# A change to a kernel

A Trainium2 kernel in raw Bass. Each change is traced through the code before it is run; then its result is given, and at the end why.

## The inputs

From the reference program:

~~~python
kernel_name = 'mk_flamingo_gated_d1_seqx_r2_0bf9e9'
~~~

The reference program's inputs, by name, type and shape:

~~~text
x: float32 [16, 256, 1024]
ctx_512: float32 [16, 256, 256]
g_xattn: float32 [1]
g_ffn: float32 [1]
L0_ffn_w_cls: float32 [64, 1024]
L0_ffn_bias: float32 [64]
L0_ffn_w_gate_up: float32 [32, 1024, 1024]
L0_ffn_w_down: float32 [32, 512, 1024]
~~~

## The kernel

This version passes the check below. Parts that the changes do not touch are left out, as marked.

~~~python
from contextlib import ExitStack
import concourse.bass as bass
from concourse import mybir
F32 = mybir.dt.float32
F16 = mybir.dt.float16
I32 = mybir.dt.int32
U32 = mybir.dt.uint32
ALU = mybir.AluOpType
ACT = mybir.ActivationFunctionType
AXX = mybir.AxisListType.X
P = 128
D = 32
G = 4
KV = 8
NH = G * KV
S = 256
T2 = S // P
H = NH * D
KB = H // P
NROUTED = 32
NALL = 64
TOPK = 8
CAP = 512
CT = CAP // P
# ... lines 25 to 29 left out
XS_SCALE = 64.0
C_SCALE = 16.0
W_SCALE = 256.0
A_SCALE = 32.0
M_SCALE = 32768.0
VW = 2 * D
# ... lines 36 to 41 left out
Y_BANK = (4, 0, 2, 4)
FREE = 2
Y_FREE = 8
class Tally:
    def __init__(self, engine, sem, base=0):
        self.engine, self.sem, self.base, self.n = engine, sem, base, 0
    def add(self, instruction):
# ... lines 49 to 51 left out
    def wait(self, value=None):
# ... lines 53 to 55 left out
def gated_block_kernel(nc, x, ctx_512, g_xattn, g_ffn, w_cls, bias, w_gate_up, w_down, out, nb=16, ne=NROUTED):
    ntok = nb * S
    x_v = x.rearrange("b (t p) h -> b p t h", p=P)
    c_v = ctx_512.rearrange("b (t p) h -> b p t h", p=P)
    o_v = out.rearrange("b (t p) h -> b p t h", p=P)
# ... lines 61 to 69 stand in the diff
        stack = [whole]
        def sb(name, shape, dt=F32):
            return stack[-1].enter_context(nc.sbuf_tensor(name, shape, dt))
        def sem(name):
# ... lines 74 to 79 stand in the diff
        stack.append(first)
        x1 = sb("x1", [P, T2, H])
        xq = sb("xq", [P, T2, H])
        qf = sb("qf", [P, 2, 2, S])
        qh = sb("qh", [P, 2, 4, S], F16)
        ql = sb("ql", [P, 2, 4, S], F16)
        cx = sb("cx", [P, T2, KV, D])
        kd = sb("kd", [P, T2, KV, 96], F16)
        qs = sb("qs", [98, 2, NH, S], F16)
        ks = sb("ks", [98, 2, KV, S], F16)
        prob = sb("prob", [P, 8, G * S])
        xr = sb("xr", [P, T2, H])
        xn = sb("xn", [P, T2, H])
        vf = sb("vf", [P, 2, T2, KV, VW])
        ot = sb("ot", [P, 2, G // 2, S])
        mx = sb("mx", [P, T2, NH])
        mpair = sb("mpair", [P, 2, T2, 2, NH // 2], F16)
# ... lines 97 to 105 stand in the diff
        rstd = sb("rstd", [P, 2, T2])
        nmr = sb("nmr", [P, 2, T2])
        half = sb("half", [P, T2])
        recip = sb("recip", [P, T2, G])
        gates = sb("gates", [P, 2])
        tgate = sb("tgate", [P, 2])
# ... lines 112 to 118 stand in the diff
        slot0 = sb("slot0", [P, NROUTED])
        token = sb("token", [P, T2, TOPK])
        lg = sb("lg", [P, T2, NALL])
        lmax = sb("lmax", [P, T2])
        lneg = sb("lneg", [P, T2])
        lexp = sb("lexp", [P, T2, NALL])
        lsum = sb("lsum", [P, T2])
        lrec = sb("lrec", [P, T2])
        score = sb("score", [P, T2, NALL])
        biased = sb("biased", [P, T2, NALL])
# ... lines 129 to 131 left out
        left = sb("left", [P, T2, NALL])
        mask = sb("mask", [P, T2, NALL], F16)
        wsel = sb("wsel", [P, T2, NALL])
# ... lines 135 to 143 left out
        pick = sb("pick", [P, 2, T2, TOPK, NROUTED])
        picked = sb("picked", [P, 2, T2 * TOPK])
# ... lines 146 to 159 stand in the diff
        sg = sb("sg", [P, 2, CAP])
        a32 = sb("a32", [P, 2, CAP])
        apair = sb("apair", [P, 2, FB, CAP], F16)
        ys = sb("ys", [P, CT, H])
        ps_s = psum[:, 0:2, :]
        ps_t = psum[:, 2:4, :]
        ps_v = psum[:, 4, :].rearrange("p (u s) -> p u s", u=G // 2)
        ps_o = psum[:, 6, :].rearrange("p (t g d) -> p t g d", t=T2, g=G)
        X_BANK = (5, 7)
# ... lines 169 to 180 stand in the diff
        slots_in = [sem("slots_in0"), sem("slots_in1")]
        gslots_in = [sem("gslots_in0"), sem("gslots_in1")]
        xg_clear = sem("xg_clear")
        gathered = sem("gathered")
        first_in = [sem(f"first_in{c}") for c in range(CT)]
# ... lines 186 to 190 left out
        setup_dve = sem("setup_dve")
        setup_act = sem("setup_act")
        wc_t = sem("wc_t")
# ... lines 194 to 202 left out
        x_free = [sem("x_free0"), sem("x_free1")]
# ... lines 204 to 206 left out
        t_full, t_free = sem("t_full"), sem("t_free")
        v_full, v_free = sem("v_full"), sem("v_free")
# ... lines 209 to 215 stand in the diff
        stage1 = sem("stage1")
        wgu_hi, wgu_lo = sem("wgu_hi"), sem("wgu_lo")
        wdn_hi, wdn_lo = sem("wdn_hi"), sem("wdn_lo")
        gt_full, gt_free = sem("gt_full"), sem("gt_free")
# ... lines 220 to 223 left out
        def on(b, lag):
            return not isinstance(b, int) or 0 <= b + lag < nb
        def at_step(b, n):
            return isinstance(b, int) and b == n
        def fills_of(step):
            lag = {"K": 1, "Q": 2, "M": 1, "X": -2, "L": -2, "C": -2}
# ... lines 230 to 246 left out
        def x_bank(name, b):
            n = nth_fill(b, name) if isinstance(b, int) else nth_fill(2, name)
            return n % 2
# ... lines 250 to 255 left out
        def step_r(b, name):
            return b + 1 if name == "X0" else b + 2
# ... lines 258 to 286 left out
        def _(sp):
            sp.dma_start(gates[:, 0:1], g_xattn.rearrange("(a b) -> a b", a=1).to_broadcast([P, 1])).then_inc(small_in, 16)
            sp.dma_start(gates[:, 1:2], g_ffn.rearrange("(a b) -> a b", a=1).to_broadcast([P, 1])).then_inc(small_in, 16)
            sp.dma_start(bias_b[:], bias.rearrange("(a b) -> a b", a=1).to_broadcast([P, NALL])).then_inc(small_in, 16)
            sp.dma_start(wcraw, w_cls).then_inc(small_in, 16)
# ... lines 292 to 313 left out
            def maxima_rows(b, par, hf):
                fs = step_p(b, f"M{hf}")
                sp.wait_ge(x_free[x_bank(f"M{hf}", fs)], before(f"M{hf}", fs) + 1)
                hs = hf * NH // 2
                for part in range(2):
                    sp.dma_start(qs[96 + part:97 + part, par, hs:hs + NH // 2, :],
                                 mrow[16 * part:16 * part + 16, hf, :]).then_inc(mrow_in[hf], 16)
            def load_r(b):
                if not is_first(b):
                    sp.wait_ge(x2_ready, b)
                sp.dma_start(xr[:], x_v[b]).then_inc(xr_in, 16)
# ... lines 325 to 333 stand in the diff
                if on(b, 0):
                    maxima_rows(b, par, 1)
# ... lines 336 to 345 left out
                if on(b, 3):
                    load_c(b + 3)
# ... lines 348 to 354 stand in the diff
                    for i in range(4):
                        weights(0, i)
                if at_step(b, nb):
                    sp.wait_ge(t_full, 32 * nb)
                    for i in range(4, CHUNKS):
                        weights(0, i)
            def weights(e, i):
# ... lines 362 to 366 left out
                if i < FB:
                    for h in range(2):
                        sp.dma_start(wraw[:, i, h * HALF:(h + 1) * HALF].rearrange("p (k f) -> p k f", k=KB),
# ... lines 370 to 374 left out
            def get_slots(e, par):
                if not (isinstance(e, int) and e < 2):
                    sp.wait_ge(added, 16 * CT * (e - 1))
# ... lines 378 to 380 left out
            loops(sp, step)
            for half_out in lists_out:
# ... lines 383 to 389 stand in the diff
                elif not (isinstance(e, int) and e < 2):
                    sp.wait_ge(gathered, 16 * CT * (e - 2))
# ... lines 392 to 395 left out
            def step2(e, par, last):
                if is_first(e):
                    first_wait(sp)
                if not last:
# ... lines 400 to 403 left out
                if not last:
# ... lines 405 to 408 left out
            sp.wait_ge(added, 16 * CT * ne)
        @block.gpsimd
        def _(pool):
# ... lines 412 to 417 left out
            pool.memset(ident[:], 0.0).then_inc(consts, 1)
# ... lines 419 to 441 left out
            def carry_wait(n):
                pool.wait_ge(pool_order, n0 + n)
                pool.tensor_tensor(spare[:, 2:3], spare[:, 3:4], spare[:, 3:4], ALU.mult).then_inc(pool_order, 1)
            def power(which, n):
                pool.wait_ge(var_ready, n)
                pool.tensor_tensor(rstd[:, which], veps[:, which], half[:], ALU.pow).then_inc(rstd_ready, 1)
# ... lines 448 to 451 left out
            def low_q(b, k):
                taken, n = q_taken(b, f"Q{k}")
                pool.wait_ge(taken, n)
                pool.tensor_tensor(ql[:, k // 2, 2 * (k % 2):2 * (k % 2) + 2], qf[:, k % 2],
                                   qh[:, k // 2, 2 * (k % 2):2 * (k % 2) + 2], ALU.subtract).then_inc(qlo_ready, 1)
# ... lines 457 to 474 left out
            def step(b, par):
                for kv in range(KV):
# ... lines 477 to 485 left out
                    if kv == 3 and at_step(b, nb):
                        scatter(b - 3, 1 - par, 10, T2 * TOPK)
                    elif kv >= 3 and on(b, -3) and not at_step(b, nb):
                        if kv > 3 and not early(b):
                            paced(b, kv, kv if on(b, -4) else kv - 3)
                        if at_step(b, nb - 1) or early(b):
# ... lines 492 to 501 left out
            for half_out in lists_out:
# ... lines 503 to 509 stand in the diff
            def gather(e, par):
                pool.wait_ge(gslots_in[par], 8 * e + 16 if par == 0 else 8 * (e + 1))
                if not is_first(e):
                    pool.wait_ge(gt_full, 8 * e)
# ... lines 514 to 520 stand in the diff
                pool.wait_ge(slots_in[par], 8 * e + 16 if par == 0 else 8 * (e + 1))
                if not is_first(e):
                    pool.wait_ge(added, 16 * CT * e)
                for i, c in enumerate(BLOCK_ORDER):
                    pool.wait_ge(y_free, 8 * e + 2 * (i + 1) + Y_FREE)
                    carry_wait((CT + 1) * e + i + 3 - (max(0, e + 3 - ne) if isinstance(e, int) else 0))
                    pool.indirect_dma_start(
                        out=o_rows, out_offset=bass.IndirectOffsetOnAxis(ap=slots[:, par, c, 0:1].bitcast(U32), axis=0),
                        in_=ys[:, c, :], in_offset=None, bounds_check=ntok - 1, oob_is_err=False,
                        compute_op=ALU.add).then_inc(added, 16)
            def step2(e, par, last):
                if not isinstance(e, int) or e + 2 < ne:
                    gather(e + 2, par)
                add(e, par, last)
# ... lines 535 to 537 left out
            pool.wait_ge(added, 16 * CT * ne)
        @block.scalar
# ... lines 540 to 546 stand in the diff
                    act.wait_ge(nmr_ready, nth_norm1(b))
                    if not is_first(b):
                        act.wait_ge(x_full, of_q(b - 1, "Q3"))
                act.activation(xq[:, t], x1[:, t], ACT.Identity, scale=rstd[:, 0, t:t + 1],
                               bias=nmr[:, 0, t:t + 1]).then_inc(xq_ready, 1)
            def hi_k(b):
# ... lines 553 to 555 left out
                for c in (0, 2):
                    act.activation(kd[:, :, :, c * D:(c + 1) * D], cx[:], ACT.Copy, scale=C_SCALE).then_inc(khi_ready, 1)
            def hi_x(b, t):
                if t == 0:
# ... lines 560 to 569 stand in the diff
                act.activation(ks[0:96, par, 4 * u:4 * u + 4, :].rearrange("p k s -> p (k s)"), ps_x16[x][0:96, :],
                               ACT.Copy).then_inc(x_free[x], 1)
            def q_stack(b, k):
# ... lines 573 to 577 left out
                x = x_bank(f"Q{k}", b - 2)
                rows = ps_x[x].rearrange("p (k s) -> p k s", k=2)
                act.activation(qh[:, k // 2, 2 * (k % 2):2 * (k % 2) + 2], rows, ACT.Copy)
                act.activation(qf[:, k % 2], rows, ACT.Copy).then_inc(x_free[x], 1)
            def m_rows(b, hf):
# ... lines 583 to 585 left out
                x = x_bank(f"M{hf}", step_p(b, f"M{hf}"))
                act.activation(mrow[:, hf, :], ps_x16[x][0:32, 0:S], ACT.Copy).then_inc(x_free[x], 1)
# ... lines 588 to 600 stand in the diff
                    act.wait_ge(v_full, 8 * b + kv - 3)
                for pr in range(2):
                    act.wait_ge(t_full, 32 * b + 4 * kv + 2 * tt + pr + 1)
                    act.activation(prob[:, u, 512 * pr:512 * pr + 512], ps_t[:, pr], ACT.Exp,
                                   scale=1.0 / (XS_SCALE * C_SCALE * float(D) ** 0.5)).then_inc(t_free, 1)
            def take_heads(b, kv):
# ... lines 607 to 610 left out
                act.activation(ot[:, kv % 2], ps_v, ACT.Copy).then_inc(v_free, 1)
            def gu_hi(e, j, h):
# ... lines 613 to 616 left out
                act.activation(wgu[:, j % 2, h, 0], wraw[:, j, h * HALF:(h + 1) * HALF], ACT.Copy,
                               scale=W_SCALE).then_inc(wgu_hi, 1)
            def dn_hi(e, n2):
                act.wait_ge(w_in[FB + n2], 32 * (e + 1))
                if not is_first(e):
                    act.wait_ge(y_full, 8 * e)
                act.activation(wdn[:, n2, 0], wraw[:, FB + n2], ACT.Copy, scale=W_SCALE).then_inc(wdn_hi, 1)
# ... lines 624 to 660 left out
            act.wait_ge(lexp_ready, 2 * nb)
            act.activation(tgate[:, 0:1], tgate[:, 1:2], ACT.Copy).then_inc(stage1, 1)
            act.wait_ge(stage1, 4)
            act.activation(tgate[:, 0:1], tgate[:, 1:2], ACT.Copy).then_inc(y_free, Y_FREE)
            def silu(e, j):
                n = FB * e + j
                act.wait_ge(gu_full, 2 * n + 1)
                act.wait_ge(a32_ready, n - 1 + FREE)
                act.activation(sg[:, j % 2], ps_gu[:, j % 2, 0], ACT.Silu, scale=1.0 / (XS_SCALE * W_SCALE)).then_inc(sg_ready, 1)
            def act_hi(e, j):
                n = FB * e + j
                act.wait_ge(a32_ready, n + 1 + FREE)
                if not is_first(e) and j == 0:
                    act.wait_ge(y_full, 8 * e)
                act.activation(apair[:, 0, j], a32[:, j % 2], ACT.Copy).then_inc(ahi_ready, 1)
            def y_out(e, par, i, n2):
                c = BLOCK_ORDER[i]
                act.wait_ge(y_full, 8 * e + 2 * i + n2 + 1)
                if not is_first(e) and i == 0 and n2 == 0:
# ... lines 680 to 685 stand in the diff
                    for h in range(2):
                        if h == 1:
# ... lines 688 to 690 left out
                        elif not last:
                            gu_hi(e + 1, j - 2, h)
                    if j < 2:
                        dn_hi(e, j)
# ... lines 695 to 701 stand in the diff
            setup = Tally(dve, dve_order)
# ... lines 703 to 718 stand in the diff
                for t in range(T2):
                    for c in range(2):
                        tally.add(dve.bn_stats(stats[:, which, t, c], src[:, t, 512 * c:512 * c + 512]))
                tally.wait()
                carry_wait(tally)
                for t in range(T2):
                    tally.add(dve.bn_aggr(mv[:, which, t], stats[:, which, t]))
                tally.wait()
                scale = XS_SCALE ** -2
                dve.tensor_scalar(veps[:, which], mv[:, which, :, 1], scale, LN_EPS * scale, ALU.mult, ALU.add).then_inc(var_ready, 1)
            def norm_shift(which, n):
                dve.wait_ge(rstd_ready, n)
                dve.scalar_tensor_tensor(out=nmr[:, which], in0=mv[:, which, :, 0], scalar=-1.0, in1=rstd[:, which],
                                         op0=ALU.mult, op1=ALU.mult).then_inc(nmr_ready, 1)
# ... lines 733 to 735 left out
            def low_k(b):
                dve.wait_ge(khi_ready, 2 * b + 2)
                dve.scalar_tensor_tensor(out=kd[:, :, :, D:2 * D].rearrange("p t k d -> p (t k) d"),
                                         in0=cx[:].rearrange("p t k d -> p (t k) d"), scalar=C_SCALE,
                                         in1=kd[:, :, :, 0:D].rearrange("p t k d -> p (t k) d"),
                                         op0=ALU.mult, op1=ALU.subtract).then_inc(kd_ready, 1)
            def maxima(b, kv, t):
                for pr in range(2):
# ... lines 744 to 748 left out
                    dve.tensor_reduce(mx[:, t, h:h + 5:4], ps_s[:, pr].rearrange("p (h s) -> p h s", h=2),
                                      AXX, ALU.max).then_inc(s_free, 1)
            def max_pairs(b, hf, tally):
# ... lines 752 to 755 left out
                link(dve.tensor_scalar(mpair[:, hf, :, 0, :], src, -1.0 / M_SCALE, None, ALU.mult), tally)
                dve.scalar_tensor_tensor(out=mpair[:, hf, :, 1, :], in0=src, scalar=-1.0 / M_SCALE,
                                         in1=mpair[:, hf, :, 0, :], op0=ALU.mult, op1=ALU.subtract).then_inc(mpair_ready, 1)
            def heads_out(b, kv, tally):
                dve.wait_ge(o_full, 8 * b + kv + 1)
                link(dve.reciprocal(recip[:], ps_o[:, :, :, D]), tally)
                dve.tensor_tensor(at[:, :, G * kv:G * kv + G, :], ps_o[:, :, :, 0:D],
                                  recip[:].unsqueeze(3).to_broadcast([P, T2, G, D]), ALU.mult).then_inc(o_free, 1)
            def residual(b, tally):
                dve.wait_ge(xr_in, 16 * (b + 1))
# ... lines 766 to 791 stand in the diff
                link(dve.reciprocal(lrec[:], lsum[:]), tally)
                link(dve.tensor_tensor(score[:], lexp[:], bc(lrec[:].unsqueeze(2), [P, T2, NALL]), ALU.mult), tally)
                link(dve.tensor_tensor(biased[:], score[:], bc(bias_b[:].unsqueeze(1), [P, T2, NALL]), ALU.add), tally)
                carry_wait(tally)
                for t in range(T2):
                    tally.add(dve.max(top[:, t], biased[:, t]))
                tally.wait()
                carry_wait(tally)
                for t in range(T2):
                    tally.add(dve.max_index(topi[:, t], top[:, t], biased[:, t]))
                    tally.add(dve.match_replace(left[:, t], top[:, t], biased[:, t], -1e30))
                tally.wait()
                dve.tensor_tensor(mask[:], left[:], biased[:], ALU.not_equal).then_inc(mask_ready, 1)
                tally.add(dve.tensor_copy(topf[:], topi[:]))
# ... lines 806 to 823 left out
            def positions(b, tally):
                x = x_bank("C", step_r(b, "C"))
                dve.wait_ge(x_full, of_r(b, "C"))
                px = ps_x[x][:, 0:3 * NROUTED].rearrange("p (t e) -> p t e", t=3)
                link(dve.tensor_tensor(pos[:], px[:, 0:2], bc(carry[:].unsqueeze(1), [P, T2, NROUTED]), ALU.add), tally)
                dve.tensor_tensor(carry[:], px[:, 2], carry[:], ALU.add).then_inc(x_free[x], 1)
# ... lines 830 to 837 left out
            def entries_b(b, par, tally):
# ... lines 839 to 845 left out
                dve.tensor_scalar(token[:], token[:], float(S), None, ALU.add).then_inc(entry_ready, 1)
# ... lines 847 to 855 left out
            def gu_lo(e, j, h):
                dve.wait_ge(wgu_hi, 2 * FB * e + 2 * j + h + 1)
                dve.scalar_tensor_tensor(out=wgu[:, j % 2, h, 1], in0=wraw[:, j, h * HALF:(h + 1) * HALF], scalar=W_SCALE,
                                         in1=wgu[:, j % 2, h, 0], op0=ALU.mult, op1=ALU.subtract).then_inc(wgu_lo, 1)
            def dn_lo(e, n2):
                dve.wait_ge(wdn_hi, 2 * e + n2 + 1)
                dve.scalar_tensor_tensor(out=wdn[:, n2, 1], in0=wraw[:, FB + n2], scalar=W_SCALE, in1=wdn[:, n2, 0],
                                         op0=ALU.mult, op1=ALU.subtract).then_inc(wdn_lo, 1)
            def step(b, par):
# ... lines 865 to 870 left out
                for kv in range(KV):
# ... lines 872 to 877 left out
                        entries_a(b - 3, tally)
                    if kv == 3 and on(b, -1):
# ... lines 880 to 887 stand in the diff
                    if kv >= 3 and on(b, 0):
                        heads_out(b, kv - 3, tally)
# ... lines 890 to 898 left out
                        max_pairs(b + 1, 0, tally)
                    if kv == 4 and on(b, 2):
# ... lines 901 to 908 stand in the diff
                        router_w(b - 2, tally)
                    if kv >= 4 and at_step(b, nb + 2):
                        gu_lo(0, (kv - 4) // 2, kv % 2)
                    if kv == 0 and at_step(b, nb + 1):
                        dve.wait_ge(v_full, 8 * nb)
                        dve.memset(xg[:], 0.0).then_inc(xg_clear, 1)
                tally.close(own(b))
            loops(dve, step, mybir.EngineType.DVE)
            dve.wait_ge(x_free[x_bank("C", nb + 1)], before("C", nb + 1) + 1)
            dve.tensor_copy(filled[:], carry[0:1, :]).then_inc(filled_set, 1)
            dve.memset(spare[:, 4:5], 0.0).then_inc(stage1, 1)
            dve.memset(spare[:, 0:1], 0.0).then_inc(a32_ready, FREE)
# ... lines 921 to 930 stand in the diff
                dve.wait_ge(sg_ready, n + 1)
                if not (isinstance(n, int) and n < 2):
                    dve.wait_ge(alo_ready, n - 1)
                dve.scalar_tensor_tensor(out=a32[:, j % 2], in0=ps_gu[:, j % 2, 1],
                                         scalar=A_SCALE / (XS_SCALE * W_SCALE), in1=sg[:, j % 2],
                                         op0=ALU.mult, op1=ALU.mult).then_inc(a32_ready, 1)
            def act_lo(e, j):
                n = FB * e + j
                dve.wait_ge(ahi_ready, n + 1)
                dve.tensor_tensor(apair[:, 1, j], a32[:, j % 2], apair[:, 0, j], ALU.subtract).then_inc(alo_ready, 1)
            def step2(e, par, last):
                for j in range(FB):
                    gate_up(e, j)
                    for h in range(2):
# ... lines 945 to 948 left out
                        elif not last:
# ... lines 950 to 952 left out
                if not last:
# ... lines 954 to 957 left out
            loops2(dve, step2)
# ... lines 959 to 973 stand in the diff
                    pe.wait_ge(x_free[x_bank(name, b)], n)
                return ps_x16[x_bank(name, b)]
            def k_transpose(b, u):
                pe.wait_ge(kd_ready, b + 1)
                px = take_bank(f"K{u}", b - 1)
                for k in range(4):
                    for t in range(T2):
                        mm = pe.transpose(px[0:96, k * S + t * P:k * S + (t + 1) * P], kd[:, t, 4 * u + k, 0:96], ident[:])
                mm.then_inc(x_full, 1)
            def q_transpose(b, k):
                if k == 0:
                    pe.wait_ge(xq_ready, 2 * (b + 1))
                take_bank(f"Q{k}", b - 2)
                px = ps_x[x_bank(f"Q{k}", b - 2)]
                for i in range(2):
                    for t in range(T2):
                        mm = pe.transpose(px[:, (2 * i + t) * P:(2 * i + t + 1) * P],
                                          xq[:, t, (2 * k + i) * P:(2 * k + i + 1) * P], identf[:])
                mm.then_inc(x_full, 1)
            def m_transpose(b, hf):
                pe.wait_ge(mpair_ready, 2 * b + hf + 1)
                px = take_bank(f"M{hf}", step_p(b, f"M{hf}"))
                for t in range(T2):
                    mm = pe.transpose(px[0:32, t * P:(t + 1) * P], mpair[:, hf, t].rearrange("p a h -> p (a h)"), ident[:])
                mm.then_inc(x_full, 1)
            def scores(b, par, kv, t):
                if kv % 4 == 0 and t == 0:
                    u = kv // 4
                    pe.wait_ge(q_in[u], 192 * (b + 1))
                    pe.wait_ge(x_free[x_bank(f"K{u}", b - 1)], before(f"K{u}", b - 1) + 1)
                for pr in range(2):
# ... lines 1005 to 1007 left out
                    for i in range(2):
                        h = head(kv, 2 * pr + i)
                        mm = pe.matmul(ps_s[:, pr, i * S:(i + 1) * S], qs[0:96, par, h, t * P:(t + 1) * P],
                                       ks[0:96, par, kv, :], start=True, stop=True)
                    mm.then_inc(s_full, 1)
# ... lines 1013 to 1022 left out
            def values(b, par, kv, u):
# ... lines 1024 to 1030 left out
                for tt in range(2):
                    for i in range(2):
                        g = 2 * u + i
                        mm = pe.matmul(ps_v[VW * i:VW * (i + 1), u, :], vf[:, par, tt, kv, :],
                                       prob[:, (2 * kv + tt) % 8, g * S:(g + 1) * S], start=(tt == 0), stop=(tt == 1))
                if u == 1:
                    mm.then_inc(v_full, 1)
            def o_transpose(b, kv):
# ... lines 1039 to 1042 left out
                for t in range(T2):
                    for u in range(G // 2):
                        mm = pe.transpose(ps_o[:, t, 2 * u:2 * u + 2, :].rearrange("p g d -> p (g d)"),
                                          ot[:, kv % 2, u, t * P:(t + 1) * P], identf[:])
# ... lines 1047 to 1056 stand in the diff
                    pe.wait_ge(x_free[x_bank(name, b + 2)], before(name, b + 2) + 1)
# ... lines 1058 to 1068 stand in the diff
                take_bank("C", b + 2)
                px = ps_x[x_bank("C", b + 2)]
                m0, m1 = mask[:, 0, 0:NROUTED], mask[:, 1, 0:NROUTED]
                n = NROUTED
                pe.matmul(px[:, 0:n], tri[:], m0, start=True, stop=True)
                pe.matmul(px[:, n:2 * n], ones[:], m0, start=True, stop=False)
                pe.matmul(px[:, n:2 * n], tri[:], m1, start=False, stop=True)
                pe.matmul(px[:, 2 * n:3 * n], ones[:], m0, start=True, stop=False)
                pe.matmul(px[:, 2 * n:3 * n], ones[:], m1, start=False, stop=True).then_inc(x_full, 1)
# ... lines 1078 to 1118 left out
                        x_transpose(b - 1, 0)
            loops(pe, step, mybir.EngineType.PE)
# ... lines 1121 to 1134 stand in the diff
                pe.wait_ge(gt_free, 8 * e + 2 * nt + FREE)
                pe.wait_ge(a32_ready, n - 1 + FREE)
                pe.wait_ge(y_free, 8 * e - 4 + 2 * s + Y_FREE)
                for h in range(2):
                    pe.wait_ge(wgu_lo, 2 * n + h + 1)
                    w = wgu[:, s, h].rearrange("p a (k f) -> p a k f", k=KB)
                    for k in range(KB):
                        for a, c in TERMS:
                            mm = pe.matmul(ps_gu[:, s, h, 0:nt * P], w[:, a, k, :], xgt[:, c, k, 0:nt * P],
                                           start=(k == 0 and (a, c) == (0, 0)), stop=(k == KB - 1 and a == 1))
                    mm.then_inc(gu_full, 1)
            def down_part(c, n2, k):
                i = BLOCK_ORDER.index(c)
                w = wdn[:, n2].rearrange("p a (k h) -> p a k h", k=FB)
                for a, o in ((0, 0), (1, 0), (0, 1)):
                    mm = pe.matmul(psum[:, Y_BANK[i] + n2, :], apair[:, o, k, c * P:(c + 1) * P], w[:, a, k, :],
                                   start=(k == 0 and (a, o) == (0, 0)), stop=(k == FB - 1 and o == 1))
                return mm
            def down(e, c, skipped):
# ... lines 1154 to 1156 left out
                if i > 0:
                    pe.wait_ge(a32_ready, FB * e + FB - 2 + i + FREE)
                for ks in (range(FB - 1), range(FB - 1, FB)):
                    for n2 in range(2):
                        if FB - 1 in ks:
                            pe.wait_ge(alo_ready, FB * e + FB)
                        elif i == 0:
                            pe.wait_ge(y_free, 8 * e + n2 - 1 + Y_FREE)
                        for k in ks:
                            mm = down_part(c, n2, k)
                        if FB - 1 in ks:
                            mm.then_inc(y_full, 1 + 2 * skipped * n2)
            def products(e, nt):
# ... lines 1170 to 1174 left out
                if nt == 1:
                    pe.wait_ge(y_free, 8 * e + Y_FREE)
                    pe.matmul(psum[:, Y_BANK[0] + 1, 0:1], ident[:], ident[:, 0:1], start=True, stop=True).then_inc(y_full, 2 * (CT - 1))
            def closing(e, last):
# ... lines 1179 to 1183 left out
                for k in range(FB):
                    pe.wait_ge(alo_ready, FB * e + k + 1)
                    mm = down_part(0, 0, k)
                    if not last and k < 2:
                        t_rows(e + 1, 2 + k)
                mm.then_inc(y_full, 1)
            def opening(e, nt):
                if e is None or not is_first(e):
                    pe.wait_ge(y_free, 8 * ((ne if e is None else e) - 1) + 2 + Y_FREE)
                    for k in range(FB):
                        mm = down_part(0, 1, k)
                        if k == 0 and e is not None and nt <= 2:
                            mm.then_inc(gt_full, 4)
                        if k + 4 < 2 * nt:
                            t_rows(e, k + 4, CT - nt if k + 5 == 2 * nt else 0)
                    mm.then_inc(y_full, 1)
# ... lines 1200 to 1244 left out
~~~

## The check

Each version is built for the chip and then run in the instruction-level simulator with its race detector on. The run must end, and the outputs must be finite and agree with the reference within bounds. A version can fail by a data race, a semaphore race, a deadlock, NaN or inf, wrong values, a read of memory that it has not written, or a refusal by the build. The simulator fills memory that was never written with NaN and refuses most reads of bytes that still belong to an earlier tile.

## Change 1, to the kernel above

~~~diff
--- before.py
+++ after.py
@@ -61,9 +61,9 @@
     o_rows = out.rearrange("b s h -> (b s) h")
     gu_v = w_gate_up.rearrange("e (k p) (h f) -> e p k h f", p=P, h=2)
     dn_v = w_down.rearrange("e (k p) h -> e p k h", p=P)
-    pairs = nc.dram_tensor("pairs", [ntok, 2 * H], F16).ap()
+    rows = nc.dram_tensor("rows", [ntok, H], F32).ap()
     lists = nc.dram_tensor("lists", [NROUTED * CAP, 2], I32).ap()
-    pairs_v = pairs.rearrange("(b t p) h -> b p t h", p=P, t=T2)
+    rows_v = rows.rearrange("(b t p) h -> b p t h", p=P, t=T2)
     lists_v = lists.rearrange("(e c p) w -> e p c w", p=P, c=CT)
     lists_all = lists.rearrange("(p a) w -> p (a w)", p=P)
     with ExitStack() as whole:
@@ -74,6 +74,7 @@
             return whole.enter_context(nc.semaphore(name))
         psum = whole.enter_context(nc.psum_tensor("psum", [P, 8, 512], F32))
         ident = sb("ident", [P, P], F16)
+        identf = sb("identf", [P, P])
         spare = sb("spare", [P, 5])
         filled = sb("filled", [1, NROUTED], I32)
         first = ExitStack()
@@ -97,9 +98,8 @@
         mrow = sb("mrow", [32, 2, S], F16)
         at = sb("at", [P, T2, NH, D])
         x2 = sb("x2", [P, T2, H])
-        xs = sb("xs", [P, T2, 2, H], F16)
-        xt = sb("xt", [P, 2, T2, KB, P], F16)
-        wc = sb("wc", [P, KB, 2, NALL], F16)
+        xt = sb("xt", [P, T2, KB, P])
+        wc = sb("wc", [P, KB, NALL])
         stats = sb("stats", [P, 2, T2, 2, 6])
         mv = sb("mv", [P, 2, T2, 2])
         veps = sb("veps", [P, 2, T2])
@@ -112,7 +112,6 @@
         tg_at = sb("tg_at", [P, 1])
         tg_ff = sb("tg_ff", [P, 1])
         bias_b = sb("bias_b", [P, NALL])
-        identf = sb("identf", [P, P])
         tri = sb("tri", [P, P], F16)
         ones = sb("ones", [P, P], F16)
         iota_e = sb("iota_e", [P, NROUTED])
@@ -146,14 +145,13 @@
         dest = sb("dest", [P, 2, T2 * TOPK], I32)
         entry = sb("entry", [P, 2, T2 * TOPK, 2], I32)
         wcraw = at[0:NALL, 0].rearrange("p h d -> p (h d)")
-        wcpair = prob[0:NALL, 0, :].bitcast(F16).rearrange("p (u h) -> p u h", u=2)
         empty = sb("empty", [P, NROUTED * CT, 2], I32)
         stack.pop()
         first.close()
         wraw = sb("wraw", [P, CHUNKS, 2048])
         wgu = sb("wgu", [P, 2, 2, 2, HALF], F16)
         wdn = sb("wdn", [P, 2, 2, 2048], F16)
-        xg = sb("xg", [P, CT, 2, H], F16)
+        xg = sb("xg", [P, CT, H])
         xgt = sb("xgt", [P, 2, KB, CAP], F16)
         gslots = sb("gslots", [P, 2, CT, 2], I32)
         slots = sb("slots", [P, 2, CT, 2], I32)
@@ -169,12 +167,12 @@
         ps_x = [psum[:, k, :] for k in X_BANK]
         ps_x16 = [psum[:, k, :].bitcast(F16) for k in X_BANK]
         ps_gu = psum[:, 0:4, :].rearrange("p (r h) n -> p r h n", r=2)
-        ps_g16 = [psum[:, 6, :].bitcast(F16), psum[:, 7, :].bitcast(F16)]
+        ps_g = [psum[:, 6, :], psum[:, 7, :]]
         small_in = sem("small_in")
         x1_in, cx_in, xr_in = sem("x1_in"), sem("cx_in"), sem("xr_in")
         v_in = sem("v_in")
         mrow_in = [sem("mrow_in0"), sem("mrow_in1")]
-        x2_out, pairs_out = sem("x2_out"), sem("pairs_out")
+        x2_out, rows_out = sem("x2_out"), sem("rows_out")
         lists_set = sem("lists_set")
         lists_out = [sem("lists_out0"), sem("lists_out1")]
         w_in = [sem(f"w_in{i}") for i in range(CHUNKS)]
@@ -209,7 +207,7 @@
         o_full, o_free = sem("o_full"), sem("o_free")
         x2_ready = sem("x2_ready")
         xhi_ready = sem("xhi_ready")
-        xs_ready = sem("xs_ready")
+        gh_ready = sem("gh_ready")
         lneg_ready, lexp_ready = sem("lneg_ready"), sem("lexp_ready")
         mask_ready = sem("mask_ready")
         entry_ready = sem("entry_ready")
@@ -325,9 +323,9 @@
             def store_x2(b):
                 sp.wait_ge(x2_ready, b + 1)
                 sp.dma_start(o_v[b], x2[:]).then_inc(x2_out, 16)
-            def store_pairs(b):
-                sp.wait_ge(xs_ready, 2 * b + 2)
-                sp.dma_start(pairs_v[b], xs[:].rearrange("p t a h -> p t (a h)")).then_inc(pairs_out, 16)
+            def store_rows(b):
+                sp.wait_ge(xhi_ready, 2 * b + 2)
+                sp.dma_start(rows_v[b], xn[:]).then_inc(rows_out, 16)
             def step(b, par):
                 if on(b, 1):
                     q_rows(b + 1, 1 - par, 1)
@@ -348,7 +346,7 @@
                 if on(b, 1):
                     maxima_rows(b + 1, 1 - par, 0)
                 if on(b, -1):
-                    store_pairs(b - 1)
+                    store_rows(b - 1)
                 if at_step(b, nb - 1):
                     sp.wait_ge(q_in[1], 192 * nb)
                     sp.wait_ge(x_full, of_p(nb - 1, "K1"))
@@ -383,7 +381,7 @@
                 sp.wait_ge(half_out, 8 * T2 * TOPK * nb)
             sp.wait_ge(stage1, 4)
             sp.wait_ge(x2_out, 16 * nb)
-            sp.wait_ge(pairs_out, 16 * nb)
+            sp.wait_ge(rows_out, 16 * nb)
             def get_gslots(e, par):
                 if isinstance(e, int) and e == 2:
                     first_wait(sp)
@@ -503,7 +501,7 @@
                 pool.wait_ge(half_out, 8 * T2 * TOPK * nb)
             pool.memset(slots[:], 0).then_inc(stage1, 1)
             pool.wait_ge(stage1, 4)
-            pool.wait_ge(pairs_out, 16 * nb)
+            pool.wait_ge(rows_out, 16 * nb)
             pool.wait_ge(x2_out, 16 * nb)
             pool.wait_ge(xg_clear, 1)
             n0 += carries(nb + 3)
@@ -514,7 +512,7 @@
                 carry_wait(e if isinstance(e, int) and e < 2 else (CT + 1) * (e - 2) + 2)
                 for c in range(CT):
                     pool.indirect_dma_start(
-                        out=xg[:, c].rearrange("p a h -> p (a h)"), out_offset=None, in_=pairs,
+                        out=xg[:, c], out_offset=None, in_=rows,
                         in_offset=bass.IndirectOffsetOnAxis(ap=gslots[:, par, c, 0:1].bitcast(U32), axis=0),
                         bounds_check=ntok - 1, oob_is_err=False).then_inc(first_in[c] if is_first(e) else gathered, 16)
             def add(e, par, last):
@@ -540,7 +538,6 @@
         def _(act):
             act.wait_ge(small_in, 64)
             act.activation(tgate[:], gates[:], ACT.Tanh).then_inc(setup_act, 1)
-            act.activation(wcpair[:, 0, :], wcraw, ACT.Copy, scale=W_SCALE).then_inc(setup_act, 1)
             act.wait_ge(consts, 2)
             def norm_q(b, t):
                 if t == 0:
@@ -560,10 +557,9 @@
                     act.wait_ge(nmr_ready, nth_norm2(b))
                     if not is_first(b):
                         act.wait_ge(x_full, of_r(b - 1, "X3"))
-                        act.wait_ge(pairs_out, 16 * b)
-                for to in (xs[:, t, 0, :], xn[:, t]):
-                    act.activation(to, x2[:, t], ACT.Identity, scale=rstd[:, 1, t:t + 1],
-                                   bias=nmr[:, 1, t:t + 1]).then_inc(xhi_ready, 1)
+                        act.wait_ge(rows_out, 16 * b)
+                act.activation(xn[:, t], x2[:, t], ACT.Identity, scale=rstd[:, 1, t:t + 1],
+                               bias=nmr[:, 1, t:t + 1]).then_inc(xhi_ready, 1)
             def k_stack(b, par, u):
                 act.wait_ge(x_full, of_p(b, f"K{u}"))
                 x = x_bank(f"K{u}", b - 1)
@@ -588,13 +584,13 @@
             def x_stack(b, u):
                 act.wait_ge(x_full, of_r(b, f"X{u}"))
                 x = x_bank(f"X{u}", step_r(b, f"X{u}"))
-                act.activation(xt[:, u % 2, u // 2].rearrange("p k s -> p (k s)"), ps_x16[x],
+                act.activation(xt[:, u // 2, 4 * (u % 2):4 * (u % 2) + 4].rearrange("p k s -> p (k s)"), ps_x[x],
                                ACT.Copy).then_inc(x_free[x], 1)
             def router_exp(b):
                 act.wait_ge(lneg_ready, b + 1)
                 for t in range(T2):
                     act.activation(lexp[:, t], lg[:, t], ACT.Exp, bias=lneg[:, t:t + 1],
-                                   scale=1.0 / (XS_SCALE * W_SCALE)).then_inc(lexp_ready, 1)
+                                   scale=1.0 / XS_SCALE).then_inc(lexp_ready, 1)
             def exps(b, kv, tt):
                 u = (2 * kv + tt) % 8
                 if tt == 0 and not (is_first(b) and kv < 4):
@@ -680,6 +676,11 @@
                     act.wait_ge(added, 16 * CT * e)
                 act.activation(ys[:, c, n2 * 512:(n2 + 1) * 512], psum[:, Y_BANK[i] + n2, :], ACT.Copy,
                                scale=slots[:, par, c, 1:2].bitcast(F32)).then_inc(y_free, 1)
+            def take_hi(e, u):
+                c, k = u // 2, 4 * (u % 2)
+                act.wait_ge(gt_full, 8 * e + u + 1)
+                act.activation(xgt[:, 0, k:k + 4, c * P:(c + 1) * P], ps_g[u % 2].rearrange("p (k t) -> p k t", k=4),
+                               ACT.Copy).then_inc(gh_ready, 1)
             def step2(e, par, last):
                 for j in range(FB):
                     silu(e, j)
@@ -695,7 +696,12 @@
                 act.wait_ge(slots_in[par], 8 * e + 16 if par == 0 else 8 * (e + 1))
                 for i in range(CT):
                     for n2 in range(2):
+                        if i == CT - 1 and not last:
+                            for u in range(4 * n2, 4 * n2 + 4):
+                                take_hi(e + 1, u)
                         y_out(e, par, i, n2)
+            for u in range(8):
+                take_hi(0, u)
             loops2(act, step2)
         @block.vector
         def _(dve):
@@ -703,16 +709,13 @@
             def link(ins, tally):
                 tally.add(ins)
                 tally.wait()
-            dve.wait_ge(setup_act, 2)
+            dve.wait_ge(setup_act, 1)
             dve.tensor_copy(tg_at[:], tgate[:, 0:1]).then_inc(setup_dve, 1)
             dve.tensor_scalar(tg_ff[:], tgate[:, 1:2], ROUTE_SCALE / (A_SCALE * W_SCALE), None, ALU.mult).then_inc(setup_dve, 1)
-            dve.scalar_tensor_tensor(out=wcpair[:, 1, :], in0=wcraw, scalar=W_SCALE, in1=wcpair[:, 0, :],
-                                     op0=ALU.mult, op1=ALU.subtract).then_inc(setup_dve, 1)
-            for u in range(2):
-                dve.wait_ge(wc_t, u + 1)
-                dve.tensor_copy(wc[:, :, u, :], ps_x16[0][:, 0:KB * NALL].rearrange("p (k e) -> p k e", k=KB)).then_inc(setup_dve, 1)
+            dve.wait_ge(wc_t, 1)
+            dve.tensor_copy(wc[:].rearrange("p k e -> p (k e)"), ps_x[0][:, 0:KB * NALL]).then_inc(setup_dve, 1)
             dve.wait_ge(consts, 2)
-            dve.wait_ge(setup_dve, 5)
+            dve.wait_ge(setup_dve, 3)
             def carry_wait(tally):
                 tally.add(dve.memset(spare[:, 0:1], 0.0))
             def norm_stats(src, which, tally):
@@ -766,26 +769,22 @@
                 dve.wait_ge(o_free, 8 * (b + 1))
                 if not is_first(b):
                     dve.wait_ge(x2_out, 16 * b)
-                    dve.wait_ge(xs_ready, 2 * b)
+                    dve.wait_ge(xhi_ready, 2 * b)
                 dve.scalar_tensor_tensor(out=x2[:].rearrange("p t h -> p (t h)"), in0=at[:].rearrange("p t h d -> p (t h d)"),
                                          scalar=tg_at[:], in1=xr[:].rearrange("p t h -> p (t h)"),
                                          op0=ALU.mult, op1=ALU.add).then_inc(x2_ready, 1)
             def stats_x(b, tally):
                 dve.wait_ge(x2_ready, b + 1)
                 norm_stats(x2, 1, tally)
-            def low_x(b, t):
-                dve.wait_ge(xhi_ready, 4 * b + 2 * t + 2)
-                dve.tensor_tensor(xs[:, t, 1], xn[:, t], xs[:, t, 0], ALU.subtract).then_inc(xs_ready, 1)
             def bc(ap, shape):
                 return ap.to_broadcast(shape)
             def router_a(b, tally):
                 x = x_bank("L", step_r(b, "L"))
                 dve.wait_ge(x_full, of_r(b, "L"))
-                dve.tensor_reduce(lg[:], ps_x[x][:, 0:2 * T2 * NALL].rearrange("p (t a e) -> p t e a", t=T2, a=2),
-                                  AXX, ALU.add).then_inc(x_free[x], 1)
+                dve.tensor_copy(lg[:].rearrange("p t e -> p (t e)"), ps_x[x][:, 0:T2 * NALL]).then_inc(x_free[x], 1)
                 dve.wait_ge(x_free[x], before("L", step_r(b, "L")) + 1)
                 link(dve.tensor_reduce(lmax[:], lg[:], AXX, ALU.max), tally)
-                dve.tensor_scalar(lneg[:], lmax[:], -1.0 / (XS_SCALE * W_SCALE), None, ALU.mult).then_inc(lneg_ready, 1)
+                dve.tensor_scalar(lneg[:], lmax[:], -1.0 / XS_SCALE, None, ALU.mult).then_inc(lneg_ready, 1)
             def router_b(b, tally):
                 dve.wait_ge(lexp_ready, 2 * b + 2)
                 link(dve.tensor_reduce(lsum[:], lexp[:], AXX, ALU.add), tally)
@@ -880,8 +879,6 @@
                         stats_x(b - 1, tally)
                     if kv == 4 and on(b, -1):
                         norm_shift(1, nth_norm2(b - 1))
-                    if kv == 6 and on(b, -1):
-                        low_x(b - 1, 0)
                     scored(kv, 1)
                     if kv < 3 and on(b, -1):
                         heads_out(b - 1, kv + KV - 3, tally)
@@ -901,8 +898,6 @@
                         low_k(b + 2)
                     if kv == 5 and on(b, -2):
                         router_b(b - 2, tally)
-                    if kv == 6 and on(b, -1):
-                        low_x(b - 1, 1)
                     if kv == 6 and on(b, -2):
                         positions(b - 2, tally)
                     if kv == 7 and on(b, -2):
@@ -921,10 +916,10 @@
             dve.memset(spare[:, 1:2], 0.0).then_inc(gt_free, FREE)
             dve.wait_ge(stage1, 4)
             def take_t(e, u):
-                c, part = u // 2, u % 2
-                dve.wait_ge(gt_full, 8 * e + u + 1)
-                dve.tensor_copy(xgt[:, part, :, c * P:(c + 1) * P],
-                                ps_g16[u % 2].rearrange("p (k t) -> p k t", k=KB)).then_inc(gt_free, 1)
+                c, k = u // 2, 4 * (u % 2)
+                dve.wait_ge(gh_ready, 8 * e + u + 1)
+                dve.tensor_tensor(xgt[:, 1, k:k + 4, c * P:(c + 1) * P], ps_g[u % 2].rearrange("p (k t) -> p k t", k=4),
+                                  xgt[:, 0, k:k + 4, c * P:(c + 1) * P], ALU.subtract).then_inc(gt_free, 1)
             def gate_up(e, j):
                 n = FB * e + j
                 dve.wait_ge(gu_full, 2 * n + 2)
@@ -959,15 +954,11 @@
         @block.tensor
         def _(pe):
             pe.wait_ge(consts, 2)
-            pe.wait_ge(setup_act, 2)
+            pe.wait_ge(small_in, 64)
+            for k in range(KB):
+                mm = pe.transpose(ps_x[0][:, k * NALL:(k + 1) * NALL], wcraw[:, k * P:(k + 1) * P], identf[0:NALL, 0:NALL])
+            mm.then_inc(wc_t, 1)
             pe.wait_ge(setup_dve, 3)
-            for u in range(2):
-                if u:
-                    pe.wait_ge(setup_dve, 4)
-                for k in range(KB):
-                    mm = pe.transpose(ps_x16[0][:, k * NALL:(k + 1) * NALL], wcpair[:, u, k * P:(k + 1) * P], ident[0:NALL, 0:NALL])
-                mm.then_inc(wc_t, 1)
-            pe.wait_ge(setup_dve, 5)
             def take_bank(name, b):
                 n = before(name, b)
                 if not (isinstance(n, int) and n == 0):
@@ -1047,10 +1038,12 @@
                 mm.then_inc(o_full, 1)
             def x_transpose(b, u):
                 if u in (0, 2):
-                    pe.wait_ge(xs_ready, 2 * b + u // 2 + 1)
-                px = take_bank(f"X{u}", step_r(b, f"X{u}"))
-                for k in range(KB):
-                    mm = pe.transpose(px[:, k * P:(k + 1) * P], xs[:, u // 2, u % 2, k * P:(k + 1) * P], ident[:])
+                    pe.wait_ge(xhi_ready, 2 * b + u // 2 + 1)
+                take_bank(f"X{u}", step_r(b, f"X{u}"))
+                px = ps_x[x_bank(f"X{u}", step_r(b, f"X{u}"))]
+                for k in range(4):
+                    at_k = 4 * (u % 2) + k
+                    mm = pe.transpose(px[:, k * P:(k + 1) * P], xn[:, u // 2, at_k * P:(at_k + 1) * P], identf[:])
                 mm.then_inc(x_full, 1)
             def logits(b):
                 for name in ("X2", "X3"):
@@ -1058,11 +1051,9 @@
                 take_bank("L", b + 2)
                 px = ps_x[x_bank("L", b + 2)]
                 for t in range(T2):
-                    for part in range(2):
-                        for k in range(KB):
-                            mm = pe.matmul(px[:, t * 2 * NALL:(t + 1) * 2 * NALL], xt[:, part, t, k, :],
-                                           wc[:, k].rearrange("p a e -> p (a e)"), start=(part == 0 and k == 0),
-                                           stop=(part == 1 and k == KB - 1))
+                    for k in range(KB):
+                        mm = pe.matmul(px[:, t * NALL:(t + 1) * NALL], xt[:, t, k, :], wc[:, k],
+                                       start=(k == 0), stop=(k == KB - 1))
                 mm.then_inc(x_full, 1)
             def counts(b):
                 pe.wait_ge(mask_ready, b + 1)
@@ -1121,14 +1112,15 @@
             pe.wait_ge(x_free[x_bank("C", nb + 1)], before("C", nb + 1) + 1)
             pe.transpose(ps_x16[1][0:32, 0:P], ident[:, 0:32], ident[:]).then_inc(stage1, 1)
             def t_rows(e, u, skipped=0):
-                c, part = u // 2, u % 2
+                c = u // 2
                 if is_first(e):
                     pe.wait_ge(first_in[c], 16)
                 elif u == 0:
                     pe.wait_ge(gathered, 16 * CT * e)
                 pe.wait_ge(gt_free, 8 * e + u - 1 + FREE)
-                for k in range(KB):
-                    mm = pe.transpose(ps_g16[u % 2][:, k * P:(k + 1) * P], xg[:, c, part, k * P:(k + 1) * P], ident[:])
+                for k in range(4):
+                    at_k = 4 * (u % 2) + k
+                    mm = pe.transpose(ps_g[u % 2][:, k * P:(k + 1) * P], xg[:, c, at_k * P:(at_k + 1) * P], identf[:])
                 mm.then_inc(gt_full, 1 + 2 * skipped)
             TERMS = ((0, 0), (0, 1), (1, 0))
             def up(e, n, s, nt):
~~~

### Trace

1. The hunks, in order.
- DRAM `pairs` (F16, 2H) becomes `rows` (F32, H).
- `identf` moves to the outer stack, before `first`.
- `xs` goes; `xt` becomes F32 [P,2,8,128]; `wc` F32 [P,8,64]; `wcpair` goes.
- `xg` becomes F32 [P,4,1024]; `ps_g` is banks 6, 7 as F32.
- `pairs_out` becomes `rows_out`; `xs_ready` goes; `gh_ready` is new.
- SP `store_rows` waits `xhi_ready` 2b+2 and stores `xn`; the gather reads `rows`.
- ACT: one setup activation goes; `hi_x` writes only `xn`; `x_stack` copies F32; `router_exp` scale; new `take_hi`, called before `loops2` and inside the `y_out` loop.
- DVE: setup counts; `residual` waits `xhi_ready`; `low_x` goes; `router_a` copies; `take_t` subtracts and waits `gh_ready`.
- PE: setup transposes; `x_transpose`, `logits`, `t_rows` in F32.

2. Space. Per partition, stage one loses `xs` (8 KiB); `xt` stays 8 KiB, `wc` 2 KiB. Stage two: `xg` stays 16 KiB and gains `identf`, 512 bytes. Growth is small. The move keeps `identf` alive for `t_rows` after `first.close()`.

3. Setup. `setup_act` gets one increment and DVE waits for 1. `setup_dve` counts `tg_at`, `tg_ff`, `wc`: 3, which both waits use. PE waits `consts` 2 and `small_in` 64, four DMAs of 16, before it reads `wcraw`. Which Pool writes `consts` 2 covers is left out. Eight transposes of 64 columns fill 512 fp32, bank 5 exactly. DVE reads after `wc_t` 1, and PE reuses the bank after `setup_dve` 3. ACT loses no wait.

4. `xhi_ready` now counts 2 per batch. `store_rows(0)` waits 2, `store_rows(15)` waits 32. `x_transpose` waits 2b+1 for t=0 and 2b+2 for t=1. `residual(b)` waits 2b, so both reads of `x2` by `hi_x(b-1)` are done. Can `hi_x(b)` overwrite `xn` early? Its readers are now the DMA and PE: `act.wait_ge(rows_out, 16 * b)` and `act.wait_ge(x_full, of_r(b - 1, "X3"))` cover both. `low_x` took only its `xhi_ready` wait with it.

5. Router values. u=0..3 maps to `xn[:, u//2]` blocks 4(u%2)..+3 and lands in `xt[:, u//2, 4(u%2):+4]`; 512 columns each. `logits` runs two groups one after the other in one bank; the start of t=1 clears bits only after t=0 is complete. W_SCALE leaves `wc`, `lneg` and the Exp scale together. The values agree.

6. Counts in stage two. ACT increments `gh_ready` 8 times per expert, DVE's `take_t` waits 8e+u+1, as it did on `gt_full`. `t_rows(e,u)` waits `gt_free` 8e+u+1 (FREE=2), that is `take_t(e,u-2)`, which follows `take_hi(e,u-2)`. Bank 6+u%2 is thus visited PE, ACT, DVE, PE in semaphore order. The subtract has one PSUM input and an F16 SBUF output: legal. For a skipped u, `gt_full` jumps ahead with no later `t_rows` of that expert, so no write meets those reads.

7. Can `take_hi(e+1)` overwrite `xgt[:, 0]` under `up(e)`? It waits `gt_full`, raised by `t_rows(e+1)`, which `closing(e)` and `opening` issue after the products. The Trainium skill, "TensorE: Matmul & The Clock Gate", states that matmuls complete in program order, so the wait closes this for the printed calls. The calls of `t_rows(e+1, 0)` and `(e+1, 1)` are left out.

8. ACT order at the end of expert e, not last. i = CT-1 = 3. The stream is: six `y_out` (i=0..2), `take_hi(e+1, 0..3)`, `y_out(3,0)`, `take_hi(e+1, 4..7)`, `y_out(3,1)`. `y_out(3,0)` waits `y_full` 8e+7, `y_out(3,1)` waits 8e+8. `y_free` starts at 8, and each `y_out` adds 1: after six it is 8e+14, after seven 8e+15.

9. PE side. `closing(e)` runs `down_part(0,0,k)`, issues `t_rows(e+1,2)` and `(e+1,3)` at k=0,1, then raises `y_full`. `opening(e+1)` waits `y_free >= 8e + 2 + 8`, runs `down_part(0,1,k)`, issues `t_rows(e+1,k+4)`, then raises `y_full`. So block c=0 supplies increments 8e+7 and 8e+8, which fits i=3 with `Y_BANK[3]` = 4, banks 4 and 5; `BLOCK_ORDER` itself is left out. The wait for 8e+10 is `y_out(0,1)`, the earlier reader of bank 5.

10. Is there a cycle? Trip e=0. `t_rows(1,2)` waits `gt_free` 11, that is `take_t(1,0)`, which needs `gh_ready` 9, `take_hi(1,0)`, which needs ACT past six `y_out`, so `y_full` 6 and `gt_full` 9. `y_full` 6 comes from `products`, directly or through `1 + 2 * skipped * n2` or, for nt=1, the `2 * (CT - 1)` matmul; all precede `closing`. The six `y_out` also need `slots_in` and `added`, from expert e-1. `gt_full` 9 and 10 come from `t_rows(1,0)` and `(1,1)`, which wait `gt_free` 9 and 10, from expert 0. These must precede `t_rows(1,2)`, since the count is cumulative. Then `take_hi(1,2..3)` follow `t_rows(1,2..3)`, and `closing` raises `y_full` 7.

11. Second half. `opening(1)` needs `y_free` 10, long met. `t_rows(1,4)` waits `gt_free` 13, `take_t(1,2)`, already possible. `take_hi(1,4)` sits behind `y_out(3,0)`, which has `y_full` 7. `t_rows(1,6)` needs `take_t(1,4)`, which needs `take_hi(1,4)` and `t_rows(1,4)`. `y_full` 8 follows, then `y_out(3,1)`. With nt<=2 `mm.then_inc(gt_full, 4)` at k=0 releases u=4..7; with nt=3 `t_rows(e,5,1)` adds 3. No printed PE wait on `y_free` ahead of these needs `y_out(3,*)` of the same expert: `up(e+1)` waits `y_free` 8e+12+2s, at most 8e+14, and the nt=1 wait of 8e+16 comes after `opening`. No cycle forms.

12. DVE. `take_t(e+1)` is called under `if not last:` in lines left out; the printed shape puts that after the j loop, so `gate_up` and `act_lo` of expert e precede it and ACT's six `y_out` do not hang on a blocked DVE. For the last expert ACT skips `take_hi`, under the same `last`.

13. Expert 0. The eight `take_hi(0,u)` follow `act.wait_ge(stage1, 4)` and the `y_free` seed, and precede `silu(0,0)`. `up(0)` needs `gt_free` from them. `t_rows(0,u)` needs `first_in[c]` and `take_t(0,u-2)`. Whether PE or DVE waits on ACT stage-two work before those calls is decided in lines left out. A skipped u for expert 0 would read bank 6 or 7; both were written in stage one, and `up` reads only columns 0:nt*P.

14. Values. `rows` holds `xn`; hi is F16 of it, lo is the F16 remainder, as the pair was before. `xgt[:, c, k]` keeps its layout. `dve.memset(xg[:], 0.0)` still covers rows the gather skips.

15. Weighing. No race, count mismatch, cycle or illegal operand follows from the printed lines. The riskiest new access is ACT's read of banks 6 and 7 in `take_hi`, closed against PE by `act.wait_ge(gt_full, 8 * e + u + 1)` and against DVE by `dve.wait_ge(gh_ready, 8 * e + u + 1)`. The remaining risk is a deadlock or race from the placement of calls left out. The forecast is a pass.

Verdict before the run: it passes the check (chance of passing: 70 in 100).

### Result

The version failed with a data race.

~~~text
PsumBankConflict: PSUM bank conflict (core 0): Activation READ(psum) and the earlier DVE READ(psum) both use PSUM bank 6, partitions 0-31, and nothing orders them: the earlier instruction is DVE instruction #1861 and engine Activation is only synchronized with DVE instructions through #1860.
Prior Instruction I-6567 : DVE TensorTensor wait:S[gh_ready]>=R[DVE_tmp_6564] out=[dt.float16@xgt_set+4352:[[8192, 128], [512, 4], [1, 128]]] in=[dt.float32@psum_set+3072:[[4096, 128], [1, 512]], dt.float16@xgt_set+256:[[8192, 128], [512, 4], [1, 128]]] op=AluOpType.subtract  update:S[gt_free]++1
Current Instruction I-3857 : ACT Activation wait:S[gt_full]>=R[Activation_tmp_3854] out=[dt.float16@xgt_set+384:[[8192, 128], [512, 4], [1, 128]]] in=[dt.float32@psum_set+3072:[[4096, 128], [1, 512]], 0, 1, 0] func=ActivationFunctionType.Copy  update:S[gh_ready]++1
~~~

## Trying a fix

The message sets an Activation read of bank 6 against an earlier DVE read of it. `xgt_set+4352` is 4096 + 256: part 1, c = 2, so `take_t(e, 4)`. `xgt_set+384` is c = 3, so `take_hi(e, 6)`. When `t_rows(e, 6)` runs, its wait on `gt_free` puts it after `take_t(e, 4)`, and `gt_full` passes that order to ACT. For a skipped u, `1 + 2 * skipped` or `mm.then_inc(gt_full, 4)` raises `gt_full` early, and ACT reads the bank with nothing behind `take_t(e, u - 2)`. Step 6 ruled out only writes, but two reads collide too. The change's `act.wait_ge(gt_full, 8 * e + u + 1)` is insufficient. ACT needs the `gt_free` count that `t_rows` awaits; placed in `take_hi`, it covers both banks and every skip path.

~~~diff
--- before.py
+++ after.py
@@ -680,4 +680,5 @@
                 c, k = u // 2, 4 * (u % 2)
                 act.wait_ge(gt_full, 8 * e + u + 1)
+                act.wait_ge(gt_free, 8 * e + u - 1 + FREE)
                 act.activation(xgt[:, 0, k:k + 4, c * P:(c + 1) * P], ps_g[u % 2].rearrange("p (k t) -> p k t", k=4),
                                ACT.Copy).then_inc(gh_ready, 1)
~~~

The count 8e+u+1 of `gt_free` includes the seed of 2 and every `take_t` through (e, u-2), so DVE has left the bank before ACT reads it. That `take_t` needs only an earlier `take_hi`, and unskipped blocks already carried this dependency through PE, so no cycle should form. All counted increments come from DVE in order. The remaining risk is a second fault, hidden so far, around call placements left out. Chance of passing: 86 in 100.

The patched version passed the check.

The run confirms the cause: with ACT waiting on `gt_free`, the version passes; it was not run on a chip. The patch cures the fault, since it orders the two readers themselves. For a block whose `t_rows` runs, the new wait repeats what PE had already awaited. The change stays whole, and the printed lines show no other place to mend.

## Why change 1 failed

The rule that decides the case comes from the Trainium skill, "PSUM — Partial Sum Buffer": two engines on one bank and quadrant at once collide, reads against reads included. The jumps of `gt_full` also stand in the kernel before the change, where DVE alone read banks 6 and 7 in stage two.

A chip would be harmed whenever the reads overlap (not run): status 1004, and possibly wrong values in columns that `up` uses: for example with nt=3 through `take_t(e, 4)` or `take_t(e, 5)`, with nt=2 through `take_t(e, 2)` or `take_t(e, 3)`, against ACT's read for u+2.

The trace in hindsight. Step 6 reached the place and dismissed it: "For a skipped u, `gt_full` jumps ahead with no later `t_rows` of that expert, so no write meets those reads." Its order "PE, ACT, DVE, PE" holds only where `t_rows(e, u)` runs, since that call carried the only printed wait that put DVE's read before the next visit to the bank.

Step 11 counted the jumps of 4 and 3, but tested them only for a cycle. Running u=4 and u=6 against bank 6 there would have shown that `take_hi` had no wait on DVE.

Step 15 is false in calling the read closed "against DVE by `dve.wait_ge(gh_ready, 8 * e + u + 1)`". That line orders DVE after ACT for the same u, not ACT's u+2 after DVE's u. Its sentence "No race, count mismatch, cycle or illegal operand follows from the printed lines" is false for the race: the printed `closing`, `opening`, `t_rows`, `take_t` and `take_hi` suffice to show it.

To carry over. When a change adds a second engine that reads a PSUM bank and quadrant, check the order of the two readers in both directions, reads against reads included. Do so on every path, also where a semaphore jumps by several counts and the producer's wait for the bank is skipped.
